# Two-layer transformer forward pass over eight sequences, with expert FFNs

A Trainium2 kernel in raw Bass, and a series of changes to it. Each change is traced through the code, then its result is given.

The sync engine loads the weights and the first `x_in`, then runs `Fori(0, B)` beside the four compute engines, one sequence for each of `B` = 8 passes. In a pass the tensor engine multiplies into eight PSUM banks, the scalar engine copies them out and applies `Exp`, `Gelu` and `Relu`, Pool masks the diagonal blocks of `probs` and takes inverse roots, and the vector engine does the norms, maxima, gating and residual sums into `x`. The sync engine fills the rotating `stk` buffers during attention and stores `x` after `x_done`. At the end of a pass each compute engine adds one to `part_done`; the sync engine waits for four, clears `pass_sems` and raises `next_pass`, for which every compute engine waits before its next pass. `stored`, `x_loaded`, `next_pass` and the weight semaphores are declared before `first` and count up over the whole program.

## The inputs

The reference program's inputs, by name, type and shape:

~~~text
L0_attn_x: float32 [8, 1024, 256]
L0_attn_w_qkv: float32 [256, 768]
L0_attn_w_out: float32 [256, 256]
L0_ffn_proj: float32 [256, 16]
L0_ffn_C1: float32 [16, 128]
L0_ffn_Win1: float32 [257, 128]
L0_ffn_Wout1: float32 [1024, 128]
L0_ffn_C2: float32 [16, 128]
L0_ffn_Win2: float32 [1025, 128]
L0_ffn_Wout2: float32 [256, 128]
L1_attn_Wq_down: float32 [256, 1024]
L1_attn_Wk_down: float32 [256, 1024]
L1_attn_Wv_down: float32 [256, 1024]
L1_attn_Wq_up_c: float32 [64, 8]
L1_attn_Wq_up_e: float32 [64, 8]
L1_attn_Wk_up_c: float32 [64, 8]
L1_attn_Wk_up_e: float32 [64, 8]
L1_attn_Wv_up: float32 [64, 16]
L1_attn_Wc: float32 [256, 256]
L1_ffn_Ws1: float32 [256, 128]
L1_ffn_Ws2: float32 [128, 256]
L1_ffn_W1: float32 [8, 256, 128]
L1_ffn_W2: float32 [8, 128, 256]
L1_ffn_Wr: float32 [256, 8]
~~~

## The kernel

This version passes the check below. Parts that the changes do not touch are left out, as marked.

~~~python
import concourse.bass as bass
from concourse import mybir
from concourse.alu_op_type import AluOpType as ALU
from contextlib import ExitStack
F32 = mybir.dt.float32
BF16 = mybir.dt.bfloat16
ACT = mybir.ActivationFunctionType
AX = mybir.AxisListType
P = 128
BANK = 512
LN_EPS = 1e-5
NEG = -1.0e30
LOWEST = -3.0e38
B, T, D = 8, 1024, 256
H = 16
DH = D // H
TT = T // P
KD = D // P
NC = T // BANK
TPC = TT // NC
L = 64
E0, R, O = 16, 128, 1024
OC = O // P
NE, FE = 8, 128
HG = 4
NG = H // HG
MH = P // DH
SCALE = DH ** -0.5
NP = 3
ROWS_A = DH * 2 * NP
ROWS_S = ROWS_A + DH
ROWS = ROWS_S + NP
STACK_DMAS = 5
NBUF = 3
MAX_AT_STEP = [[7], [6], [5], [4], [3, 2], [1, 0], [], []]
MT_STEP = 6
NORM_STEP = 1
def score_parts(i):
    return [(p, min(BANK, P * (i + 1) - BANK * p)) for p in range(NC) if P * (i + 1) > BANK * p]
def query_range(j, c):
    return max(P * j, BANK * c), BANK * (c + 1)
def plan_banks():
    place, used = {}, [0] * 8
    def put(key, bank):
        place[key] = (bank, used[bank])
        used[bank] += 1
# ... lines 47 to 128 left out
def transformer_kernel(nc, x_d, w_qkv_d, w_out_d, proj_d, c1_d, win1_d, wout1_d, c2_d, win2_d, wout2_d,
# ... lines 130 to 134 left out
    with ctx:
        def sb(name, shape, dt=F32):
            return ctx.enter_context(nc.sbuf_tensor(name, shape, dt))
# ... lines 138 to 145 left out
        vaug = sb("vaug", [P, TT, H, DH + 1])
        oT = sb("oT", [P, T])
        mx = sb("mx", [P, HG, TT, 2])
        negm = sb("negm", [P, HG * TT])
# ... lines 150 to 180 left out
        zu = sb("zu", [P, TT, E0])
        cum = oT[:, 0:3 * 2 * TT * E0].rearrange("p (a t k) -> p a t k", a=3, k=E0)
        gate = sb("gate", [P, TT, NE])
        flat = probs[:, :, :, :].rearrange("p a h t -> p (a h t)")
        scratch = [flat[:, BANK * i:BANK * (i + 1)] for i in range(16)]
        qf, qs, qc, qr = (scratch[2 * i:2 * i + 2] for i in range(4))
        aT = flat[0:E0, 0:T]
        gsb = [scratch[2 + i] for i in range(4)]
        z1 = scratch[6:8]
        hsb = scratch[8:12]
        z2 = scratch[12:14]
        hr = scratch[0:4]
        hq = scratch[4:8]
        down = flat[:, 0:3 * KD * H * L].rearrange("p (w k n) -> p w k n", w=3, k=KD)
        stage = stk[:, :, :, :, :].rearrange("p b w h t -> p (b w h t)").bitcast(F32)
        dT = stage[:, 0:3 * 8 * D].rearrange("p (w b d) -> p w b d", w=3, b=8)
        up = stage[:, 6144:6144 + 3 * DH].rearrange("p (w d) -> p w d", w=3)
        wo1_s = stage[:, 6400:6400 + OC * R].rearrange("p (o r) -> p o r", o=OC)
        wo2_s = stage[:, 7424:7424 + KD * R].rearrange("p (o r) -> p o r", o=KD)
        ps = ctx.enter_context(nc.psum_tensor("ps", [P, 8 * BANK], F32))
        bank = [ps[:, BANK * b:BANK * (b + 1)] for b in range(8)]
        st_pair = [ps[:, 2 * BANK * i:2 * BANK * (i + 1)] for i in range(2)]
        s_bank = bank[4:6]
        o_bank = bank[6:8]
        def sem(name):
            return ctx.enter_context(nc.semaphore(name))
        w_loaded = sem("w_loaded")
        w_const = sem("w_const")
        w_full = sem("w_full")
        w_drained = sem("w_drained")
        x_loaded = sem("x_loaded")
        stored = sem("stored")
        next_pass = sem("next_pass")
        first = part_done = sem("part_done")
        begun = sem("begun")
        full = [sem("full0")] + [sem(f"full{b}") for b in range(1, 8)]
        drained = [sem(f"drained{b}") for b in range(8)]
        ln_var = sem("ln_var")
        ln_rstd = sem("ln_rstd")
        xn_ready = sem("xn_ready")
        part0_ready = sem("part0_ready")
        rest_ready = sem("rest_ready")
        part1_ready = sem("part1_ready")
        parts_ready = sem("parts_ready")
        qcos_ready = sem("qcos_ready")
        rope_ready = sem("rope_ready")
        stk_loaded = [[sem(f"stk_loaded{b}_{h}") for h in range(HG)] for b in range(NBUF)]
        m_loaded = [sem(f"m_loaded{b}") for b in range(NBUF)]
        s_full = sem("s_full")
        s_drained = sem("s_drained")
        mx_ready = sem("mx_ready")
        st_full = sem("st_full")
        exp_done = sem("exp_done")
        p_ready = sem("p_ready")
        pv_done = sem("pv_done")
        o_drained = sem("o_drained")
        ent_var = sem("ent_var")
        ent_rstd = sem("ent_rstd")
        delta_ready = sem("delta_ready")
        sqrt_ready = sem("sqrt_ready")
        a_ready = sem("a_ready")
        h_used = sem("h_used")
        gap_ready = sem("gap_ready")
        egap_ready = sem("egap_ready")
        relu_ready = sem("relu_ready")
        hq_ready = sem("hq_ready")
        x_done = sem("x_done")
        act_chain = sem("act_chain")
        last = dve_chain = sem("dve_chain")
        pass_sems = range(first.num, last.num + 1)
        def arrived(eng, *key):
            b, n = place[key]
            eng.wait_ge(full[b], n + 1)
            return bank[b]
        def begin_pass(eng, b):
            eng.wait_ge(next_pass, b + 1)
            eng.sem_inc(begun, 1)
        def read_out(*key):
            return drained[place[key][0]]
        block = ctx.enter_context(nc.Block())
        @block.sync
        def _(sp):
            loads = [
                (wqkv[0][:], w_qkv_d.rearrange("(k p) n -> p k n", p=P)),
                (wo[0][:], w_out_d.rearrange("(k p) n -> p k n", p=P)),
                (down[:, 0], wqd_d.rearrange("(k p) n -> p k n", p=P)),
                (down[:, 1], wkd_d.rearrange("(k p) n -> p k n", p=P)),
                (down[:, 2], wvd_d.rearrange("(k p) n -> p k n", p=P)),
                (wo1_s, wout1_d.rearrange("(o p) r -> p o r", p=P)),
                (wo2_s, wout2_d.rearrange("(o p) r -> p o r", p=P)),
                (projw[:], proj_d.rearrange("(k p) n -> p k n", p=P)),
                (c12[:, 0], c1_d), (c12[:, 1], c2_d),
                (win1[:], win1_d[0:D, :].rearrange("(k p) r -> p k r", p=P)),
                (bias1[:], win1_d[D:D + 1, :].rearrange("a r -> r a")),
                (win2[:], win2_d[0:O, :].rearrange("(o p) r -> p o r", p=P)),
                (bias2[:], win2_d[O:O + 1, :].rearrange("a r -> r a")),
                (wo[1][:], wc_d.rearrange("(k p) n -> p k n", p=P)),
                (wr[:], wr_d.rearrange("(k p) n -> p k n", p=P)),
                (w1[:, NE], ws1_d.rearrange("(k p) f -> p k f", p=P)),
                (w2[:, NE], ws2_d),
                (cos[:], cos_d), (sin[:], sin_d), (kidx[:], kidx_d),
            ]
            for e in range(NE):
                loads.append((w1[:, e], w1_d[e].rearrange("(k p) f -> p k f", p=P)))
                loads.append((w2[:, e], w2_d[e]))
            half = DH // 2
            for r in range(2):
                rows = slice(L * r, L * (r + 1))
                loads += [(up[rows, 0, 0:half], wquc_d), (up[rows, 0, half:DH], wque_d),
                          (up[rows, 1, 0:half], wkuc_d), (up[rows, 1, half:DH], wkue_d),
                          (up[rows, 2], wvu_d)]
            sp.dma_start(x_in[:], x_d[0].rearrange("(t p) d -> p t d", p=P)).then_inc(x_loaded, 16)
            for dst, src in loads:
                sp.dma_start(dst, src).then_inc(w_loaded, 16)
            sp.wait_ge(w_loaded, 16 * len(loads))
            sp.sem_inc(w_const, 1)
            sp.sem_inc(stored, 16)
            sp.wait_ge(part_done, 4)
            sp.sem_clear(pass_sems)
            sp.sem_inc(next_pass, 1)
            def load_stack(l, g):
                m, buf = g // 2, g % NBUF
                sp.wait_ge(parts_ready, 8 * l + 4 * (m + 1))
                if NG * l + g >= NBUF:
                    sp.wait_ge(st_full, HG * TT * (NG * l + max(g - NBUF + 1, 0)))
                for h in range(HG):
                    rows = slice(DH * ((g % 2) * HG + h), DH * ((g % 2) * HG + h + 1))
                    ends = parts[rows, m].rearrange("d w p t -> d (w p) t")[:, 0:2 * NP:2 * NP - 1, :]
                    for t in range(2):
                        block = slice(DH * NP * t, DH * NP * (t + 1))
                        k = parts[rows, m, 1, t:t + 1, :].broadcast_to([DH, NP, T])
                        sp.dma_start(stk[block, buf, 0, h, :], parts[rows, m, 0, :, :]).then_inc(stk_loaded[buf][h], 16)
                        sp.dma_start(stk[block, buf, 1, h, :], k).then_inc(stk_loaded[buf][h], 16)
                    sp.dma_start(stk[ROWS_A:ROWS_S, buf, :, h, :], ends).then_inc(stk_loaded[buf][h], 16)
            def load_max(l, g):
                sp.wait_ge(s_drained, sidx["mt", l, g] + 1)
                sp.dma_start(stk[ROWS_S:ROWS, g % NBUF, 0, :, :].rearrange("r h t -> r (h t)"),
                             mT[0:NP * HG * TT, :]).then_inc(m_loaded[g % NBUF], 16)
            with sp.Fori(0, B) as b:
                for l in range(2):
                    load_stack(l, 0)
                    load_stack(l, 1)
                    load_max(l, 0)
                    load_stack(l, 2)
                    load_max(l, 1)
                    load_stack(l, 3)
                    load_max(l, 2)
                    load_max(l, 3)
                    if l == 0:
                        for tp in range(TT // 2):
                            bk, n = place["ao", 0, tp]
                            sp.wait_ge(drained[bk], n + 1)
                        sp.dma_start(x_in[:], x_d[(b + 1) % B].rearrange("(t p) d -> p t d", p=P)).then_inc(x_loaded, 16)
                sp.wait_ge(x_done, 1)
                sp.dma_start(out_d[b].rearrange("(t p) d -> p t d", p=P), x[:]).then_inc(stored, 16)
                sp.wait_ge(part_done, 4)
                sp.sem_clear(pass_sems)
                sp.sem_inc(next_pass, 1)
            sp.wait_ge(stored, 16 * (B + 1))
            sp.wait_ge(x_loaded, 16 * (B + 1))
        @block.tensor
        def _(pe):
            def claim(*key):
                b, n = place[key]
                if n:
                    pe.wait_ge(drained[b], n)
                return bank[b], full[b]
            def in_sbuf(*key):
                b, n = place[key]
                pe.wait_ge(drained[b], n + 1)
            pe.wait_ge(w_const, 2)
            unit = 0
            def setup_bank():
                nonlocal unit
                if unit >= 4:
                    pe.wait_ge(w_drained, unit - 3)
                unit += 1
                return bank[(unit - 1) % 4]
            for u in range(2):
                pt = setup_bank()
                for i in range(4):
                    ins = pe.transpose(pt[:, P * i:P * (i + 1)], wo1_s[:, 4 * u + i, :], ident[:])
                ins.then_inc(w_full, 1)
            pt = setup_bank()
            for i in range(KD):
                ins = pe.transpose(pt[:, P * i:P * (i + 1)], wo2_s[:, i, :], ident[:])
            ins.then_inc(w_full, 1)
            for w in range(3):
                for u in range(4):
# ... lines 370 to 374 left out
            for w in range(3):
                pe.wait_ge(w_drained, 3 + 4 * (w + 1))
                for odd in range(2):
                    pt = setup_bank()
# ... lines 379 to 384 left out
                    ins.then_inc(w_full, 1)
            pe.drain().then_inc(part_done, 1)
            def transposed_x(s):
                for c in range(NC):
# ... lines 389 to 394 left out
            def need_xT(s, c):
                for kd in range(KD):
                    in_sbuf("xt", s, c, kd)
# ... lines 398 to 419 left out
            def stack_ready(l, g, h):
                uses = 1 + (g >= NBUF) + l * (1 + (g % NBUF + NBUF < NG))
                pe.wait_ge(stk_loaded[g % NBUF][h], STACK_DMAS * 16 * uses)
# ... lines 423 to 429 left out
            def normalise(l, g):
                for c in range(NC):
                    n = sidx["nm", l, g, c]
                    pe.wait_ge(s_drained, n - 1)
                    pe.wait_ge(o_drained, NC * (NG * l + g) + c + 1)
                    for i in range(TPC):
                        t = TPC * c + i
                        ins = pe.transpose(s_bank[n % 2][:, P * i:P * (i + 1)], oT[:, P * t:P * (t + 1)], ident[:])
                    ins.then_inc(s_full, 1)
            def scores_t(l, g, j, h):
# ... lines 440 to 448 left out
            def weigh_values(l, g, j, c):
                step = TT * (NG * l + g) + j
                a, z = query_range(j, c)
                if a < z:
# ... lines 453 to 455 left out
                    for h in range(HG):
                        ins = pe.matmul(o_bank[c][32 * h:32 * h + DH + 1, a - BANK * c:z - BANK * c],
                                        vaug[:, j, HG * g + h, :], probs[:, step % 2, h, a:z],
                                        start=j == 0, stop=j == TPC * (c + 1) - 1)
# ... lines 460 to 524 left out
            def first_ffn():
                transposed_x(1)
                pt, done = claim("logit")
                for t in range(TT):
                    need_xT(1, t // TPC)
                    for kd in range(KD):
                        ins = pe.matmul(pt[:, E0 * t:E0 * (t + 1)], xnT[:, kd, P * t:P * (t + 1)], projw[:, kd, :],
                                        start=kd == 0, stop=kd == KD - 1)
                ins.then_inc(done, 1)
                for c in range(NC):
                    pt, done = claim("h1", c)
                    for kd in range(KD):
                        ins = pe.matmul(pt, win1[:, kd, :], xnT[:, kd, BANK * c:BANK * (c + 1)], start=kd == 0, stop=kd == KD - 1)
                    ins.then_inc(done, 1)
                pe.wait_ge(a_ready, 1)
                for c in range(NC):
                    pt, done = claim("at", c)
                    for i in range(TPC):
                        ins = pe.transpose(pt[0:E0, P * i:P * (i + 1)], zu[:, TPC * c + i, :], ident[:])
                    ins.then_inc(done, 1)
                for c in range(NC):
                    in_sbuf("at", c)
                    for n, name in enumerate(("g1", "g2")):
                        pt, done = claim(name, c)
                        pe.matmul(pt, c12[:, n, :], aT[:, BANK * c:BANK * (c + 1)], start=True, stop=True).then_inc(done, 1)
                def hidden(c, o):
                    pt, done = claim("hid", c, o)
                    pe.matmul(pt, wout1T[:, P * o:P * (o + 1)], z1[c], start=True, stop=True).then_inc(done, 1)
                for c in range(NC):
                    in_sbuf("h1", c)
                    acc, done = claim("z2", c)
                    lag = 3
                    for o in range(OC + lag):
                        if o < OC:
                            hidden(c, o)
                        if o >= lag:
                            in_sbuf("hid", c, o - lag)
                            ins = pe.matmul(acc, win2[:, o - lag, :], hsb[(o - lag) % 4], start=o == lag, stop=o == OC + lag - 1)
                            if o < OC + lag - 1:
                                ins.then_inc(h_used, 1)
                    ins.then_inc(done, 1)
                    in_sbuf("z2", c)
                    for tp in range(TPC // 2):
                        pt, done = claim("fo", c, tp)
                        by_token(pt, lambda kd, t: z2[c][:, P * t:P * (t + 1)], lambda kd: wout2T[:],
                                 (2 * tp, 2 * tp + 1), 1).then_inc(done, 1)
            def second_ffn():
                transposed_x(3)
                pt, done = claim("route")
                for t in range(TT):
                    need_xT(3, t // TPC)
                    for kd in range(KD):
                        ins = pe.matmul(pt[:, NE * t:NE * (t + 1)], xnT[:, kd, P * t:P * (t + 1)], wr[:, kd, :],
                                        start=kd == 0, stop=kd == KD - 1)
                ins.then_inc(done, 1)
                units = [(e, c) for e in [NE, *range(NE)] for c in range(NC)]
                def up_unit(e, c):
                    pt, done = claim("he", e, c)
                    for kd in range(KD):
                        ins = pe.matmul(pt, w1[:, e, kd, :], xnT[:, kd, BANK * c:BANK * (c + 1)], start=kd == 0, stop=kd == KD - 1)
                    ins.then_inc(done, 1)
                def down_unit(u, e, c):
                    in_sbuf("he", e, c)
                    for tp in range(TPC // 2):
                        pt, done = claim("eo", e, c, tp)
                        by_token(pt, lambda kd, t: hq[u % 4][:, P * t:P * (t + 1)], lambda kd: w2[:, e, :],
                                 (2 * tp, 2 * tp + 1), 1).then_inc(done, 1)
                for u, (e, c) in enumerate(units):
                    up_unit(e, c)
                    down_unit(u, e, c)
            with pe.Fori(0, B) as b:
                begin_pass(pe, b)
                attention(0)
                first_ffn()
                attention(1)
                second_ffn()
                pe.drain().then_inc(part_done, 1)
        @block.scalar
        def _(act):
            unit = 0
            def setup_copy(dst, n=BANK):
                nonlocal unit
                act.wait_ge(w_full, unit + 1)
                src = bank[unit % 4][:, 0:n]
                if len(dst.shape) == 3:
                    src = src.rearrange("p (a n) -> p a n", a=dst.shape[1])
                act.activation(dst, src, ACT.Copy).then_inc(w_drained, 1)
                unit += 1
            for u in range(2):
                setup_copy(wout1T[:, BANK * u:BANK * (u + 1)])
            setup_copy(wout2T[:], D)
            for w in range(3):
                for u in range(4):
                    setup_copy(dT[:, w, 2 * u:2 * u + 2, :])
            for w in range(3):
                for odd in range(2):
                    act.wait_ge(w_full, unit + 1)
                    src = bank[unit % 4][:, 0:KD * D // 2].rearrange("p (k i d) -> p k i d", k=KD, d=DH)
                    dst = wqkv[1][:, :, D * w:D * (w + 1)].rearrange("p k (i o d) -> p k i o d", o=2, d=DH)[:, :, :, odd, :]
                    act.activation(dst, src, ACT.Copy).then_inc(w_drained, 1)
                    unit += 1
            act.drain().then_inc(part_done, 1)
            def copy_xT(name, s, c, kd):
                pt = arrived(act, name, s, c, kd)
                act.activation(xnT[:, kd, BANK * c:BANK * (c + 1)], pt, ACT.Copy).then_inc(read_out(name, s, c, kd), 1)
# ... lines 630 to 642 left out
            def part1(l, u, m, c, w):
                act.wait_ge(rest_ready, 8 * l + u + 1)
                act.activation(parts[:, m, w, 1, BANK * c:BANK * (c + 1)], qr[u % 2], ACT.Copy).then_inc(part1_ready, 1)
# ... lines 646 to 659 left out
            def attention(l):
                for c in range(NC):
                    for kd in range(KD):
                        copy_xT("xt", 2 * l, c, kd)
                split(l, 0)
                for tp in range(TT // 2):
                    pt = arrived(act, "v", l, tp)
                    act.activation(vaug[:, 2 * tp:2 * tp + 2, :, 0:DH], pt.rearrange("p (t h d) -> p t h d", t=2, h=H),
                                   ACT.Copy).then_inc(read_out("v", l, tp), 1)
                split(l, 1)
                def copy_o(g):
                    act.wait_ge(pv_done, TT * (NG * l + g + 1))
                    if NG * l + g > 0:
                        key = ("nm", l, g - 1, NC - 1) if g else ("nm", l - 1, NG - 1, NC - 1)
                        act.wait_ge(s_drained, sidx[key] + 1)
                    for c in range(NC):
                        act.activation(oT[:, BANK * c:BANK * (c + 1)], o_bank[c], ACT.Copy).then_inc(o_drained, 1)
                for g in range(NG):
                    for j in range(TT):
                        step = TT * (NG * l + g) + j
                        for h in range(HG):
                            n = HG * step + h
                            act.wait_ge(st_full, n + 1)
                            if step >= 2:
                                act.wait_ge(pv_done, step - 1)
                            act.activation(probs[:, step % 2, h, P * j:T], st_pair[n % 2][:, P * j:T], ACT.Exp,
                                           scale=SCALE).then_inc(exp_done, 1)
                        if g > 0 and j == 0:
                            copy_o(g - 1)
                copy_o(NG - 1)
                for c in range(NC):
                    for kd in range(KD):
                        copy_xT("yt", l, c, kd)
            def first_ffn():
                for c in range(NC):
                    for kd in range(KD):
                        copy_xT("xt", 1, c, kd)
                act.wait_ge(delta_ready, 1)
                act.activation(zt[:], zt[:], ACT.Sqrt).then_inc(sqrt_ready, 1)
                for c in range(NC):
                    pt = arrived(act, "at", c)
                    act.activation(aT[:, BANK * c:BANK * (c + 1)], pt[0:E0, :], ACT.Copy).then_inc(read_out("at", c), 1)
                for c in range(NC):
                    for n, name in enumerate(("g1", "g2")):
                        pt = arrived(act, name, c)
                        act.activation(gsb[2 * c + n], pt, ACT.Copy).then_inc(read_out(name, c), 1)
                for c in range(NC):
                    for o in range(OC):
                        pt = arrived(act, "hid", c, o)
                        n = OC * c + o
                        if o >= 4:
                            act.wait_ge(h_used, (OC - 1) * c + o - 3)
                        elif c:
                            bk, k = place["z2", c - 1]
                            act.wait_ge(full[bk], k + 1)
                        act.activation(hsb[n % 4], pt, ACT.Gelu).then_inc(read_out("hid", c, o), 1)
            def second_ffn():
                for c in range(NC):
                    for kd in range(KD):
                        copy_xT("xt", 3, c, kd)
                units = [(e, c) for e in [NE, *range(NE)] for c in range(NC)]
                def relu(u):
                    pt = arrived(act, "he", *units[u])
                    if u >= 4:
                        act.wait_ge(hq_ready, u - 3)
                    act.activation(hr[u % 4], pt, ACT.Relu).then_inc(relu_ready, 1)
                act.wait_ge(gap_ready, 1)
                act.activation(zsm[:, 1, :], zsm[:, 0, :], ACT.Exp).then_inc(egap_ready, 1)
                for u in range(len(units)):
                    relu(u)
            with act.Fori(0, B) as b:
                begin_pass(act, b)
                attention(0)
                first_ffn()
                attention(1)
                second_ffn()
                act.drain().then_inc(part_done, 1)
        @block.gpsimd
        def _(pool):
            n = 0
            def done(ins):
                nonlocal n
                n += 1
                ins.then_inc(act_chain, 1)
                pool.wait_ge(act_chain, n)
            done(pool.memset(ident[:], 0.0))
            done(pool.memset(ident_b[:], 0.0))
            done(pool.memset(mask_b[:], 0.0))
            done(pool.memset(neg_half[:], -0.5))
            for t in (ident, ident_b):
                done(pool.affine_select(out=t[:], in_=t[:], compare_op=ALU.not_equal, fill=1.0, base=0,
                                        pattern=[[-1, P]], channel_multiplier=1))
            pool.affine_select(out=mask_b[:], in_=mask_b[:], compare_op=ALU.is_ge, fill=NEG, base=0,
                               pattern=[[-1, P]], channel_multiplier=1).then_inc(w_const, 1)
            pool.drain().then_inc(part_done, 1)
            def inverse_root(s):
                for c in range(NC):
                    pool.wait_ge(ln_var, NC * s + c + 1)
                    tiles = slice(TPC * c, TPC * (c + 1))
                    pool.tensor_tensor(rstd[:, tiles], veps[:, tiles], neg_half[:, tiles], ALU.pow).then_inc(ln_rstd, 1)
            def attention(l):
                inverse_root(2 * l)
                if l:
                    for m in range(2):
                        for c in range(NC):
                            for w in range(2):
                                u = 4 * m + 2 * c + w
                                bk, k = place["qk", 1, m, c, w]
                                pool.wait_ge(drained[bk], k + 1)
                                pool.tensor_tensor(qc[u % 2], qf[u % 2], cos[:, BANK * c:BANK * (c + 1)], ALU.mult)\
                                    .then_inc(qcos_ready, 1)
                for step in range(TT * NG * l, TT * NG * (l + 1)):
                    j = step % TT
                    for h in range(HG):
                        pool.wait_ge(exp_done, HG * step + h + 1)
                        diag = probs[:, step % 2, h, P * j:P * (j + 1)]
                        pool.affine_select(out=diag, in_=diag, compare_op=ALU.is_ge, fill=0.0, base=0,
                                           pattern=[[1, P]], channel_multiplier=-1).then_inc(p_ready, 1)
            with pool.Fori(0, B) as b:
                begin_pass(pool, b)
                attention(0)
                inverse_root(1)
                pool.wait_ge(ent_var, 1)
                pool.tensor_tensor(zsm[:, 2, :], zsm[:, 1, :], neg_half[:], ALU.pow).then_inc(ent_rstd, 1)
                attention(1)
                inverse_root(3)
                pool.drain().then_inc(part_done, 1)
        @block.vector
        def _(dve):
            links = 0
            def link(ins):
                nonlocal links
                links += 1
                ins.then_inc(dve_chain, 1)
                dve.wait_ge(dve_chain, links)
            dve.memset(vaug[:], 1.0)
            dve.memset(mx[:], LOWEST)
            dve.wait_ge(w_drained, 21)
            for buf in range(NBUF):
                dve.memset(stk[ROWS_A:P, buf, 1, :, :], 1.0)
            for c in range(NC):
                dve.memset(o_bank[c], 0.0)
            dve.drain().then_inc(part_done, 1)
            def layer_norm(s, src):
                for c in range(NC):
                    tiles = range(TPC * c, TPC * (c + 1))
                    for t in tiles:
                        ins = dve.bn_stats(st6[:, t, :], src[:, t, :])
                    link(ins)
                    for t in tiles:
                        ins = dve.bn_aggr(mv[:, t, :], st6[:, t, :])
                    link(ins)
                    cs = slice(TPC * c, TPC * (c + 1))
                    dve.tensor_scalar(veps[:, cs], mv[:, cs, 1], LN_EPS, None, ALU.add).then_inc(ln_var, 1)
                for c in range(NC):
                    dve.wait_ge(ln_rstd, NC * s + c + 1)
                    for t in range(TPC * c, TPC * (c + 1)):
                        ins = dve.tensor_scalar(xn[:, t, :], src[:, t, :], mv[:, t, 0:1], rstd[:, t:t + 1],
                                                ALU.subtract, ALU.mult)
                    ins.then_inc(xn_ready, 1)
            def rest(l, m, c, w):
                u = 4 * m + 2 * c + w
                part = parts[:, m, w, 0, BANK * c:BANK * (c + 1)]
                if l == 0:
                    dve.wait_ge(part0_ready, u + 1)
                    pt = arrived(dve, "qk", l, m, c, w)
                    if u >= 2:
                        dve.wait_ge(parts_ready, u - 1)
                    dve.tensor_tensor(qr[u % 2], pt, part, ALU.subtract).then_inc(rest_ready, 1)
                    bk, k = place["qk", l, m, c, w]
                    dve.wait_ge(rest_ready, u + 1)
                    dve.sem_inc(drained[bk], 1)
                else:
                    bk, k = place["qk", l, m, c, w]
# ... lines 834 to 865 left out
            def normalise(l, g):
                for c in range(NC):
                    n = sidx["nm", l, g, c]
                    dve.wait_ge(s_full, n + 1)
                    dve.wait_ge(s_drained, n)
                    src = s_bank[n % 2].rearrange("q (t h v) -> q t h v", t=TPC, h=HG)
                    link(dve.reciprocal(rec[:], src[:, :, :, DH]))
                    dst = y[:, TPC * c:TPC * (c + 1), HG * DH * g:HG * DH * (g + 1)].rearrange("q t (h d) -> q t h d", h=HG)
                    w = rec[:].rearrange("q t (h a) -> q t h a", a=1).broadcast_to([P, TPC, HG, DH])
                    dve.tensor_tensor(dst, src[:, :, :, 0:DH], w, ALU.mult).then_inc(s_drained, 1)
            def add_to_x(tiles, pt, base, key):
                dve.tensor_tensor(x[:, tiles, :], pt.rearrange("p (t d) -> p t d", t=2), base[:, tiles, :], ALU.add)\
                    .then_inc(read_out(*key), 1)
# ... lines 879 to 882 left out
            def attention(l, src, pass_index):
                layer_norm(2 * l, src)
                units = [(c, w) for c in range(NC) for w in range(2)]
                for i, u in enumerate(units):
                    rest(l, 0, *u)
                    if i:
                        part2(l, 0, *units[i - 1])
                part2(l, 0, *units[-1])
                pending = None
                for i in reversed(range(TT)):
                    for h in range(HG):
                        for p, width in score_parts(i):
                            maximum(l, 0, i, h, p, width)
                    if pending:
                        part2(l, 1, *pending)
                        pending = None
                    if i % 2 == 0:
                        pending = units[(TT - 2 - i) // 2]
                        rest(l, 1, *pending)
                part2(l, 1, *pending)
                split_max(l, 0)
                for g in range(NG):
                    for j in range(TT):
                        if g + 1 < NG:
                            for h in range(HG):
                                for i in MAX_AT_STEP[j]:
                                    for p, width in score_parts(i):
                                        maximum(l, g + 1, i, h, p, width)
                            if j == MT_STEP:
                                split_max(l, g + 1)
                        if g > 0 and j == NORM_STEP:
                            normalise(l, g - 1)
                normalise(l, NG - 1)
                if l == 0:
                    dve.wait_ge(stored, 16 * pass_index + 16)
                for tp in range(TT // 2):
                    pt = arrived(dve, "ao", l, tp)
                    add_to_x(slice(2 * tp, 2 * tp + 2), pt, src, ("ao", l, tp))
                settled(*[("ao", l, tp) for tp in range(TT // 2)])
            def entmax():
                def wide(v):
                    return v.rearrange("p (t a) -> p t a", a=1).broadcast_to([P, TT, E0])
                def every(v):
                    return v.rearrange("p (a k) -> p a k", a=1).broadcast_to([P, TT, E0])
                pt = arrived(dve, "logit")[:, 0:TT * E0].rearrange("p (t e) -> p t e", t=TT)
                link(dve.tensor_reduce(zsm[:, 0, :], pt, AX.X, ALU.add))
                link(dve.tensor_scalar(zsm[:, 0, :], zsm[:, 0, :], 1.0 / E0, None, ALU.mult))
                dve.tensor_tensor(zc[:], pt, wide(zsm[:, 0, :]), ALU.subtract).then_inc(read_out("logit"), 1)
                settled(("logit",))
                link(dve.tensor_tensor(zt[:], zc[:], zc[:], ALU.mult))
                link(dve.tensor_reduce(zsm[:, 1, :], zt[:], AX.X, ALU.add))
                ins = dve.tensor_scalar(zsm[:, 1, :], zsm[:, 1, :], 1.0 / E0, LN_EPS, ALU.mult, ALU.add)
                ins.then_inc(ent_var, 1)
                dve.wait_ge(ent_rstd, 1)
                link(dve.scalar_tensor_tensor(zc[:], zc[:], 0.5, wide(zsm[:, 2, :]), ALU.mult, ALU.mult))
                link(dve.tensor_reduce(zsm[:, 0, :], zc[:], AX.X, ALU.max))
                link(dve.tensor_tensor(zc[:], zc[:], wide(zsm[:, 0, :]), ALU.subtract))
                zs = cum[:, 0, 0:TT, :]
                for t in range(TT):
                    ins = dve.max(zs[:, t, 0:8], zc[:, t, :])
                link(ins)
                for t in range(TT):
                    ins = dve.match_replace(zt[:, t, :], zs[:, t, 0:8], zc[:, t, :], LOWEST)
                link(ins)
                for t in range(TT):
# ... lines 948 to 974 left out
            def gated(pt, bias, key, c, n, dst, src_key):
                settled((key, c))
                dve.scalar_tensor_tensor(dst, pt, bias[:, 0:1], gsb[2 * c + n], ALU.add, ALU.mult).then_inc(read_out(*src_key), 1)
            def first_ffn():
                layer_norm(1, x)
                entmax()
                for c in range(NC):
                    pt = arrived(dve, "h1", c)
                    gated(pt, bias1, "g1", c, 0, z1[c], ("h1", c))
                for c in range(NC):
                    pt = arrived(dve, "z2", c)
                    gated(pt, bias2, "g2", c, 1, z2[c], ("z2", c))
                    for tp in range(TPC // 2):
                        pt = arrived(dve, "fo", c, tp)
                        add_to_x(slice(TPC * c + 2 * tp, TPC * c + 2 * tp + 2), pt, x, ("fo", c, tp))
                settled(*[("fo", c, tp) for c in range(NC) for tp in range(TPC // 2)])
            def second_ffn():
# ... lines 992 to 1001 left out
                link(dve.reciprocal(zsm[:, 2, :], zsm[:, 1, :]))
                link(dve.tensor_scalar(zsm[:, 2, :], zsm[:, 2, :], 1.0, None, ALU.is_ge))
                link(dve.tensor_tensor(gate[:], zc[:, :, 0:NE], zt[:, :, 0:1].broadcast_to([P, TT, NE]), ALU.is_ge))
                link(dve.tensor_tensor(gate[:], gate[:], zsm[:, 2, :].rearrange("p (t a) -> p t a", a=1)
                                       .broadcast_to([P, TT, NE]), ALU.mult))
                units = [(e, c) for e in [NE, *range(NE)] for c in range(NC)]
                def square(u):
                    e, c = units[u]
                    dve.wait_ge(relu_ready, u + 1)
                    pt = arrived(dve, "he", e, c)
                    dve.scalar_tensor_tensor(hq[u % 4], pt, 0.0, hr[u % 4], ALU.max, ALU.mult).then_inc(hq_ready, 1)
                    dve.wait_ge(hq_ready, u + 1)
                    dve.sem_inc(read_out("he", e, c), 1)
                for u, (e, c) in enumerate(units):
                    square(u)
                    for tp in range(TPC // 2):
                        key = ("eo", e, c, tp)
                        pt = arrived(dve, *key)
                        t = TPC * c + 2 * tp
                        if u >= NC:
                            settled(("eo", units[u - NC][0], c, tp))
                        if e == NE:
                            add_to_x(slice(t, t + 2), pt, x, key)
                        else:
                            dve.scalar_tensor_tensor(x[:, t, :], pt[:, 0:D], gate[:, t, e:e + 1], x[:, t, :], ALU.mult, ALU.add)
                            dve.scalar_tensor_tensor(x[:, t + 1, :], pt[:, D:2 * D], gate[:, t + 1, e:e + 1], x[:, t + 1, :],
                                                     ALU.mult, ALU.add).then_inc(read_out(*key), 1)
                dve.drain().then_inc(x_done, 1)
            with dve.Fori(0, B) as b:
                links = 0
                begin_pass(dve, b)
                dve.wait_ge(x_loaded, 16 * b + 16)
                attention(0, x_in, b)
                first_ffn()
                attention(1, x, b)
                second_ffn()
                dve.drain().then_inc(part_done, 1)
_INS = ['L0_attn_x', 'L0_attn_w_qkv', 'L0_attn_w_out', 'L0_ffn_proj', 'L0_ffn_C1', 'L0_ffn_Win1', 'L0_ffn_Wout1',
        'L0_ffn_C2', 'L0_ffn_Win2', 'L0_ffn_Wout2', 'L1_attn_Wq_down', 'L1_attn_Wk_down', 'L1_attn_Wv_down',
        'L1_attn_Wq_up_c', 'L1_attn_Wq_up_e', 'L1_attn_Wk_up_c', 'L1_attn_Wk_up_e', 'L1_attn_Wv_up', 'L1_attn_Wc',
        'L1_ffn_Ws1', 'L1_ffn_Ws2', 'L1_ffn_W1', 'L1_ffn_W2', 'L1_ffn_Wr']
def rope_tables():
    import numpy as np
    half = DH // 2
    inv = (1.0 / np.float32(10000.0) ** (np.arange(0, half, 2, dtype=np.float32) / np.float32(half))).astype(np.float32)
    freqs = np.arange(T, dtype=np.float32)[:, None] * inv[None, :]
    emb = np.concatenate((freqs, freqs), axis=-1).T
    cos = np.ones((DH, T), np.float32)
    sin = np.zeros((DH, T), np.float32)
    cos[half:] = np.cos(emb)
    sin[half:] = np.sin(emb)
    sin[half::2] *= -1.0
    return np.tile(cos, (MH, 1)), np.tile(sin, (MH, 1))
def kernel(**inputs):
    import numpy as np
    import concourse.bacc as bacc
    from concourse.bass_utils import run_bass_kernel_spmd
    nc = bacc.Bacc("TRN2", target_bir_lowering=False, num_devices=1)
    cos, sin = rope_tables()
    k = np.arange(1, E0 + 1, dtype=np.float32)
    arrays = {f"in_{name}": np.ascontiguousarray(inputs[name]) for name in _INS}
# ... lines 1063 to 1065 left out
    args = [nc.dram_tensor(name, a.shape, mybir.dt.from_np(a.dtype), kind="ExternalInput").ap() for name, a in arrays.items()]
    out = nc.dram_tensor("out", (B, T, D), F32, kind="ExternalOutput").ap()
# ... lines 1068 to 1071 left out
~~~

## The check

Each version is built for the chip and then run in the instruction-level simulator with its race detector on. The run must end, and the outputs must be finite and agree with the reference within bounds. A version can fail by a data race (a PSUM bank conflict among them), a semaphore race, a deadlock, NaN or inf, wrong values, a read of memory that it has not written, or a refusal by the build. The simulator fills memory that was never written with NaN and refuses most reads of bytes that still belong to an earlier tile.

## Change 1, to the kernel above

~~~diff
--- before.py
+++ after.py
@@ -294,7 +294,6 @@
                 sp.dma_start(dst, src).then_inc(w_loaded, 16)
             sp.wait_ge(w_loaded, 16 * len(loads))
             sp.sem_inc(w_const, 1)
-            sp.sem_inc(stored, 16)
             sp.wait_ge(part_done, 4)
             sp.sem_clear(pass_sems)
             sp.sem_inc(next_pass, 1)
@@ -336,7 +335,7 @@
                 sp.wait_ge(part_done, 4)
                 sp.sem_clear(pass_sems)
                 sp.sem_inc(next_pass, 1)
-            sp.wait_ge(stored, 16 * (B + 1))
+            sp.wait_ge(stored, 16 * B)
             sp.wait_ge(x_loaded, 16 * (B + 1))
         @block.tensor
         def _(pe):
@@ -914,7 +913,7 @@
                             normalise(l, g - 1)
                 normalise(l, NG - 1)
                 if l == 0:
-                    dve.wait_ge(stored, 16 * pass_index + 16)
+                    dve.wait_ge(stored, 16 * pass_index)
                 for tp in range(TT // 2):
                     pt = arrived(dve, "ao", l, tp)
                     add_to_x(slice(2 * tp, 2 * tp + 2), pt, src, ("ao", l, tp))
~~~

The change removes the initial `sem_inc(stored, 16)` and lowers by 16 both the vector engine's wait on `stored` in `attention` and the sync engine's closing wait. Two things are to be checked: whether the wait in `attention` holds each pass's first writes to `x` until every earlier pass's store has completed, and whether the closing wait is met only when all `B` stores have completed.

`stored` is declared before `first`, so `sem_clear(pass_sems)` leaves it alone. With the setup increment gone, only the store of `x[:]` to `out_d[b]` raises it, by 16 a pass. In pass b the vector engine waits for `16 * pass_index`, which is 16·b. Store b is issued after `wait_ge(x_done, 1)`, and the vector engine raises `x_done` long after this wait, so only stores 0 to b−1 can have counted by then. Reaching 16·b takes every increment of all of them. Pass 0 waits for 0, when no store has yet read `x`. The pass's first write of `x` is the `add_to_x` with key `("ao", l, tp)`, behind the wait on the same engine; until then `attention(0, x_in, b)` works from `x_in`. Every earlier store has completed before `x` changes.

The closing wait is for `16 * B` = 128. Eight stores of 16 give exactly 128 and nothing else adds to it, so a missing increment of any store would hold the sync engine. The program ends after all eight.

Verdict: it passes the check.

Result: the version passed the check.

## Change 2, to the kernel above

~~~diff
--- before.py
+++ after.py
@@ -914,7 +914,7 @@
                             normalise(l, g - 1)
                 normalise(l, NG - 1)
                 if l == 0:
-                    dve.wait_ge(stored, 16 * pass_index + 16)
+                    dve.wait_ge(stored, 16 * pass_index)
                 for tp in range(TT // 2):
                     pt = arrived(dve, "ao", l, tp)
                     add_to_x(slice(2 * tp, 2 * tp + 2), pt, src, ("ao", l, tp))
@@ -1029,7 +1029,7 @@
                 dve.drain().then_inc(x_done, 1)
             with dve.Fori(0, B) as b:
                 links = 0
-                begin_pass(dve, b)
+                dve.wait_ge(next_pass, b + 1)
                 dve.wait_ge(x_loaded, 16 * b + 16)
                 attention(0, x_in, b)
                 first_ffn()
~~~

The change lowers the vector engine's wait on `stored` by 16, keeping the initial `sem_inc(stored, 16)`, and replaces that engine's `begin_pass` with a plain wait on `next_pass`. Two things are to be checked: whether no wait depends on the vector engine's increment of `begun`, and whether `add_to_x` in `attention(0)` writes `x` only after the previous pass's store has finished reading it.

`begun` appears in its declaration and in `eng.sem_inc(begun, 1)`; no printed wait names it. The sync engine, which clears it, waits for `part_done`. The vector engine still waits for `next_pass` at b + 1, so its pass starts at the same point.

`stored` holds the setup 16 plus 16 per store, so 16·b is reached with b−1 stores and store b−1 is not counted. It went out on the sync queue before the `stk` loads of pass b. Its slowest dimension is 128, and those of the loads are 48 or 16, so each runs on all 16 DMA engines. The Trainium skill, "DMA: Bandwidth & Descriptors", says that within one queue of an engine a completed later descriptor means an earlier one has finished reading.

`stack_ready(0, 0, h)` waits for 80 counts, five whole loads, before products from `stk` raise `st_full`. The scalar engine waits on `st_full` for every `Exp` ahead of `copy_o(NG - 1)`; `o_drained` and `s_full` carry that to `normalise(l, NG - 1)`, which precedes `add_to_x`. The store has read `x` by then.

Verdict: it passes the check.

Result: the version passed the check.

## Change 3, on top of change 1

~~~diff
--- before.py
+++ after.py
@@ -210,10 +210,10 @@
         w_drained = sem("w_drained")
         x_loaded = sem("x_loaded")
         stored = sem("stored")
+        part_done = sem("part_done")
         next_pass = sem("next_pass")
-        first = part_done = sem("part_done")
-        begun = sem("begun")
-        full = [sem("full0")] + [sem(f"full{b}") for b in range(1, 8)]
+        first = sem("full0")
+        full = [first] + [sem(f"full{b}") for b in range(1, 8)]
         drained = [sem(f"drained{b}") for b in range(8)]
         ln_var = sem("ln_var")
         ln_rstd = sem("ln_rstd")
@@ -252,9 +252,6 @@
             b, n = place[key]
             eng.wait_ge(full[b], n + 1)
             return bank[b]
-        def begin_pass(eng, b):
-            eng.wait_ge(next_pass, b + 1)
-            eng.sem_inc(begun, 1)
         def read_out(*key):
             return drained[place[key][0]]
         block = ctx.enter_context(nc.Block())
@@ -592,7 +589,7 @@
                     up_unit(e, c)
                     down_unit(u, e, c)
             with pe.Fori(0, B) as b:
-                begin_pass(pe, b)
+                pe.wait_ge(next_pass, b + 1)
                 attention(0)
                 first_ffn()
                 attention(1)
@@ -727,7 +724,7 @@
                 for u in range(len(units)):
                     relu(u)
             with act.Fori(0, B) as b:
-                begin_pass(act, b)
+                act.wait_ge(next_pass, b + 1)
                 attention(0)
                 first_ffn()
                 attention(1)
@@ -775,7 +772,7 @@
                         pool.affine_select(out=diag, in_=diag, compare_op=ALU.is_ge, fill=0.0, base=0,
                                            pattern=[[1, P]], channel_multiplier=-1).then_inc(p_ready, 1)
             with pool.Fori(0, B) as b:
-                begin_pass(pool, b)
+                pool.wait_ge(next_pass, b + 1)
                 attention(0)
                 inverse_root(1)
                 pool.wait_ge(ent_var, 1)
@@ -1028,7 +1025,7 @@
                 dve.drain().then_inc(x_done, 1)
             with dve.Fori(0, B) as b:
                 links = 0
-                begin_pass(dve, b)
+                dve.wait_ge(next_pass, b + 1)
                 dve.wait_ge(x_loaded, 16 * b + 16)
                 attention(0, x_in, b)
                 first_ffn()
~~~

The change deletes `begun` and `begin_pass`, leaves plain waits on `next_pass`, and declares `part_done` before `first`, so that `pass_sems` begins at `full0`. Two things are to be checked: whether `pass_sems` still covers every semaphore whose count restarts each pass, and whether each `wait_ge(part_done, 4)` before `sem_clear` is met only after all four engines have drained that same pass.

`pass_sems` now runs from `full0` to `dve_chain`. Inside lie `full`, `drained`, the counters of the norms, attention and FFNs, `x_done` and `dve_chain`. `stored`, `x_loaded` and `next_pass` stay outside and are waited for with values that grow. `part_done` is outside too, though its waits keep the value 4; `begun` had no printed wait.

In setup the four engines add one each and then stand at `next_pass`, so the first wait does mean all four. After it `part_done` is never below 4, and the wait inside the loop is met at once. What holds `sem_clear` there is `sp.wait_ge(x_done, 1)`. The vector engine raises `x_done` from a drain after it has waited for every `eo` bank, the tensor engine's last product, for `relu_ready` at 18, the scalar engine's last activation, and for `ln_rstd`, Pool's last increments. Each engine then has only its drain and `part_done` left, which the clear no longer touches. Every use of `pass_sems` in the pass precedes the clear, and `next_pass` follows it.

Verdict: it passes the check.

Result: the version passed the check.

## Change 4, to the kernel above

~~~diff
--- before.py
+++ after.py
@@ -914,7 +914,7 @@
                             normalise(l, g - 1)
                 normalise(l, NG - 1)
                 if l == 0:
-                    dve.wait_ge(stored, 16 * pass_index + 16)
+                    dve.wait_ge(stored, 16 * pass_index)
                 for tp in range(TT // 2):
                     pt = arrived(dve, "ao", l, tp)
                     add_to_x(slice(2 * tp, 2 * tp + 2), pt, src, ("ao", l, tp))
~~~

The change lowers the vector engine's wait on `stored` in `attention` from `16 * pass_index + 16` to `16 * pass_index` and leaves every other line alone. Two things are to be checked: whether the value waited for, given the initial `sem_inc(stored, 16)`, counts every earlier pass's store, and whether the store of `x` has otherwise finished before the next pass's `add_to_x` overwrites `x`.

`stored` starts at 16 from `sp.sem_inc(stored, 16)` and gains 16 with each store. In pass b the vector engine now waits for 16·b, which the setup 16 and b−1 stores supply. Store b−1, the one that reads the `x` about to be overwritten, is left out of the count. In passes 0 and 1 the wait asks for no store at all.

The sync engine issues store b−1 before it raises `next_pass`, and the `stk` loads of pass b after it, on the same queue. The store spans 128 partitions; a load goes from 16 partitions to 48 or 16. Each is therefore split over all 16 DMA engines. By the Trainium skill, "DMA: Bandwidth & Descriptors", a later descriptor's completion on one queue of an engine shows that earlier ones have finished reading.

The tensor engine takes that completion in `stack_ready`, 80 counts for group 0, ahead of the products that `st_full` counts. All 128 `Exp` waits on `st_full` come before `copy_o(NG - 1)`, then `o_drained`, `s_full`, `normalise(l, NG - 1)` and finally `add_to_x`. The read of `x` is over when the overwrite begins.

Verdict: it passes the check.

Result: the version passed the check.

## Change 5, on top of change 1

~~~diff
--- before.py
+++ after.py
@@ -294,6 +294,7 @@
                 sp.dma_start(dst, src).then_inc(w_loaded, 16)
             sp.wait_ge(w_loaded, 16 * len(loads))
             sp.sem_inc(w_const, 1)
+            sp.sem_inc(stored, 16)
             sp.wait_ge(part_done, 4)
             sp.sem_clear(pass_sems)
             sp.sem_inc(next_pass, 1)
~~~

The change puts `sem_inc(stored, 16)` back into the sync engine's setup, while the waits on `stored` remain at `16 * pass_index` and `16 * B`. Two things are to be checked: whether the closing wait is met only when the last store of `x` to `out_d` has completed, and whether the wait in `attention` holds `add_to_x` until the preceding pass's store has finished reading `x`.

`stored` is never cleared, and with the setup increment it runs from 16 to 16 + 8·16 = 144. The closing line waits for `16 * B` = 128. The setup 16 and the stores of passes 0 to 6 make 16 + 112 = 128, so the wait is met with nothing from the store of pass 7. The next line waits for `x_loaded` at 144, which counts only loads; the last of these was issued before that store. After that line the sync engine issues no further DMA and waits on `stored` no more. The last 16 increments have no engine ordered after them, and the program can end before the eighth output has landed.

In `attention` the wait for 16·b is one store short as well. There the `stk` loads of pass b follow store b−1 on one queue and use all 16 DMA engines, and by the Trainium skill, "DMA: Bandwidth & Descriptors", their completion, awaited in `stack_ready`, shows the store's reads finished. `add_to_x` is safe; the unawaited last store is a semaphore race at the program's end.

Verdict: it fails with a semaphore race.

Result: the version failed with a semaphore race.

~~~text
SemaphoreRace: The program ends on core 0 but no engine of the core is ordered after these semaphore increments. Wait for each on core 0 before the program ends (a plain Pool drain also waits for Pool's own DMAs):
  semaphore $105 stored: SP (I-318) (incremented it to 144)
~~~
